# A change to a kernel

A Trainium2 kernel in Tile for eight cores. Each change is traced through the code before it is run; then its result is given, and at the end why.

## The inputs

From the reference program:

~~~python
kernel_name = 'mk_seq_postln_d1_jaxref_r8_ee95e3'
~~~

The reference program's inputs, by name, type and shape, before any split over the cores:

~~~text
L0_attn_x: bfloat16 [32, 256, 128]
L0_attn_ln_l_g: bfloat16 [128]
L0_attn_ln_l_b: bfloat16 [128]
L0_attn_ln_g_g: bfloat16 [128]
L0_attn_ln_g_b: bfloat16 [128]
L0_attn_wl_in: bfloat16 [384, 128]
L0_attn_bl_in: bfloat16 [384]
L0_attn_wl_out: bfloat16 [128, 128]
L0_attn_bl_out: bfloat16 [128]
L0_attn_wg_in: bfloat16 [384, 128]
L0_attn_bg_in: bfloat16 [384]
L0_attn_wg_out: bfloat16 [128, 128]
L0_attn_bg_out: bfloat16 [128]
L0_ffn_Wg: bfloat16 [128, 8]
L0_ffn_W1: bfloat16 [8, 128, 512]
L0_ffn_b1: bfloat16 [8, 512]
L0_ffn_W2: bfloat16 [8, 512, 128]
L0_ffn_b2: bfloat16 [8, 128]
~~~

## The kernel

This version passes the check below.

~~~python
from contextlib import ExitStack
from itertools import chain
import numpy as np
import ml_dtypes
import concourse.bass as bass
from concourse import mybir
BF = mybir.dt.bfloat16
F16 = mybir.dt.float16
F32 = mybir.dt.float32
ALU = mybir.AluOpType
ACT = mybir.ActivationFunctionType
U16 = mybir.dt.uint16
AX = mybir.AxisListType
PSUM = bass.MemoryType.PSUM
GRP = [list(range(8))]
EPS = 1e-5
CAP = 96
FCAP = CAP
SMAX = 1e18
NS = 8 * CAP
SC = 8 ** -0.5
def input_shard_spec():
    return {}
def kernel(tc, ins, outs):
    nc = tc.nc
    V, S, G, T, SY = nc.vector, nc.scalar, nc.gpsimd, nc.tensor, nc.sync
    x, out = ins["L0_attn_x"], outs[0]
    pid = nc.sync.partition_id()
    ar = np.arange
    ca = np.zeros((128, 832), np.uint16)
    def put(col, arr):
        u = np.ascontiguousarray(arr).view(np.uint16)
        ca[:, col:col + u.shape[1]] = u
    bfl = ml_dtypes.bfloat16
    put(0, np.eye(128).astype(bfl))
    put(160, (ar(128)[:, None] < ar(128)[None]).astype(bfl))
    put(288, (ar(128)[:, None] <= ar(128)[None]).astype(bfl))
    put(416, np.ones((128, 128), bfl))
    on = np.zeros((128, 4, 32), bfl)
    for j in range(4):
        on[:, j, 8 * j:8 * j + 8] = 1.0
    put(544, on.reshape(128, 128))
    f = np.zeros((128, 16), np.float32)
    for j in range(4):
        f[:, j] = (ar(128) % 32) // 8 == j
    f[:, 4:12] = 8 - ar(8)
    f[:, 12] = EPS
    f[:, 13] = ar(128)
    put(128, f)
    put(672, np.tile(float(CAP) * ar(8), (128, 1)).astype(bfl))
    put(704, (ar(128)[:, None] // 32 == (ar(128)[None] % 32) // 8).astype(bfl))
    dA = nc.inline_tensor(ca, name="cA")
    dio = nc.inline_tensor(np.tile(ar(8 * CAP), (128, 1)).astype(np.float16), name="cio")
    lt = np.zeros((8, 64), np.float32)
    for r in range(8):
        for q in range(8):
            lt[r, 8 * q:8 * q + 8] = float(q < r)
    dlt = nc.inline_tensor(lt, name="clt")
    with ExitStack() as st:
        ET = mybir.EngineType
        man = ExitStack()
        man.enter_context(tc.manual_schedule(engines={ET.PE, ET.Activation, ET.DVE}))
        cp = st.enter_context(tc.tile_pool(name="cp", bufs=1))
        wk = st.enter_context(tc.tile_pool(name="wk", bufs=2))
        apool = st.enter_context(tc.tile_pool(name="ap", bufs=8))
        gp = st.enter_context(tc.tile_pool(name="gp", bufs=3))
        psS = st.enter_context(tc.tile_pool(name="psS", bufs=2, space=PSUM))
        psA = st.enter_context(tc.tile_pool(name="psA", bufs=1, space=PSUM))
        psW = st.enter_context(tc.tile_pool(name="psW", bufs=3, space=PSUM))
        def W(shape=None, dt=F32):
            return psW.tile(shape or [128, 512], dt, tag="w", name="w")
        S.preload_act_table_set("natural_log_exp_and_others")
        xall = cp.tile([128, 4, 2, 128], BF, name="xall")
        xv = x.rearrange("(j r) (p h) d -> r p j (h d)", r=8, h=2)
        def ldx(a, b):
            SY.dma_start(out=xall[:, a:b, :, :].rearrange("p j h d -> p j (h d)"),
                         in_=xv[bass.ds(pid, 1), :, a:b, :].rearrange("o p j f -> (o p) j f"))
        kA = cp.tile([128, 832], U16, name="kA")
        wn = cp.tile([128, 8, 128], BF, name="wn")
        vecs = [cp.tile([5, 128], BF, name="vecA"), cp.tile([7, 128], BF, name="vecB")]
        def ldv(eng, which, row, key):
            n = 3 if key.endswith("_in") else 1
            eng.dma_start(out=vecs[which][row:row + n, :], in_=ins[key].rearrange("(a d) -> a d", d=128))
        S.dma_start(out=kA[:, 0:160], in_=dA[:, 0:160])
        S.dma_start(out=wn[:, 0:3, :], in_=ins["L0_attn_wg_in"].rearrange("(a p) d -> p a d", p=128))
        ldx(0, 1)
        ldv(G, 0, 3, "L0_attn_ln_g_g")
        ldv(G, 0, 4, "L0_attn_ln_g_b")
        ldv(G, 0, 0, "L0_attn_bg_in")
        ldx(1, 4)
        xloc = cp.tile([128, 128], BF, name="xloc")
        xlv = x.rearrange("(j r) s d -> r j s d", r=8)
        for j in range(4):
            SY.dma_start(out=xloc[32 * j:32 * j + 32, :],
                         in_=xlv[bass.ds(pid, 1), j, 0:32, :].rearrange("o s d -> (o s) d"))
        SY.dma_start(out=kA[:, 160:832], in_=dA[:, 160:832])
        SY.dma_start(out=wn[:, 4:7, :], in_=ins["L0_attn_wl_in"].rearrange("(a p) d -> p a d", p=128))
        SY.dma_start(out=wn[:, 3, :], in_=ins["L0_attn_wg_out"][:, :])
        SY.dma_start(out=wn[:, 7, :], in_=ins["L0_attn_wl_out"][:, :])
        ldv(G, 1, 0, "L0_attn_bl_in")
        ldv(G, 1, 3, "L0_attn_ln_l_g")
        ldv(G, 1, 4, "L0_attn_ln_l_b")
        ldv(G, 1, 5, "L0_attn_bg_out")
        ldv(G, 1, 6, "L0_attn_bl_out")
        wg = cp.tile([128, 8], BF, name="wg")
        G.dma_start(out=wg[:], in_=ins["L0_ffn_Wg"][:, :])
        w1 = cp.tile([128, 8, 512], BF, name="w1")
        SY.dma_start(out=w1[:], in_=ins["L0_ffn_W1"].rearrange("e h f -> h e f"))
        w1r = cp.tile([128, 8, 512], BF, name="w1r")
        SY.dma_start(out=w1r[:], in_=ins["L0_ffn_W1"][:, 127, :].partition_broadcast(128))
        io16 = cp.tile([128, 8 * CAP], F16, name="io16")
        SY.dma_start(out=io16[:], in_=dio[:, :])
        ltr = cp.tile([1, 64], F32, name="ltr")
        SY.dma_start(out=ltr[:], in_=dlt[bass.ds(pid, 1), :])
        w2 = cp.tile([128, 8, 4, 128], BF, name="w2")
        SY.dma_start(out=w2[:], in_=ins["L0_ffn_W2"].rearrange("e (c f) h -> f e c h", f=128))
        b2 = cp.tile([128, 8, 128], BF, name="b2")
        SY.dma_start(out=b2[:], in_=ins["L0_ffn_b2"][:, :].partition_broadcast(128))
        kb = kA[:].bitcast(BF)
        ident, triS, triI, ones = (kb[:, c:c + 128] for c in (0, 160, 288, 416))
        jmask = kb[:, 704:832]
        onesp = kb[:, 544:672]
        kf = kA[:, 128:160].bitcast(F32)
        mask4, wtie, epsc = kf[:, 0:4], kf[:, 4:12], kf[:, 12:13]
        pcol = kf[:, 13:14]
        erow = kb[0:1, 672:680]
        identf = cp.tile([128, 128], F32, name="identf")
        id16 = cp.tile([128, 128], F16, name="id16")
        on16 = cp.tile([128, 128], F16, name="on16")
        hot = cp.tile([128, 512], BF, name="hot")
        V.memset(hot[:], 0.0)
        def warm(n, w=512):
            p = W()
            for _ in range(n):
                T.matmul(p[:, 0:w], lhsT=hot[:, 0:128], rhs=hot[:, 0:w], start=True, stop=True)
        wT = cp.tile([128, 8, 128], BF, name="wT")
        def wprep(lo, hi, eng):
            pt = W([128, hi - lo, 128], BF)
            for a in range(lo, hi):
                T.transpose(pt[:, a - lo, :], wn[:, a, :], ident)
            eng(wT[:, lo:hi, :], pt[:])
        vpad = [cp.tile([128, 2, 544], BF, name=f"vpad{n}") for n in range(2)]
        locf = cp.tile([128, 4, 2, 128], F32, name="locf")
        for t in (vpad[0], vpad[1], locf):
            V.memset(t[:], 0.0)
        vcA = cp.tile([128, 5], F32, name="vcA")
        vcB = cp.tile([128, 7], F32, name="vcB")
        vbA = cp.tile([128, 5], BF, name="vbA")
        vbB = cp.tile([128, 7], BF, name="vbB")
        bo = cp.tile([128, 2], F32, name="bo")
        wgc = cp.tile([128, 8], F32, name="wgc")
        def vprep(which):
            n = 7 if which else 5
            vp = W([128, n], BF)
            T.transpose(vp[:], vecs[which][:], ident[0:n, 0:n])
            V.tensor_copy((vcB if which else vcA)[:], vp[:])
            V.tensor_copy((vbB if which else vbA)[:], vp[:])
        def bprep():
            pb = W([128, 2])
            T.matmul(pb[:, 0:1], lhsT=wT[:, 3, :], rhs=vbA[:, 2:3], start=True, stop=True)
            T.matmul(pb[:, 1:2], lhsT=wT[:, 7, :], rhs=vbB[:, 2:3], start=True, stop=True)
            V.tensor_tensor(out=bo[:], in0=pb[:], in1=vcB[:, 5:7], op=ALU.add)
            pg = W([128, 8])
            T.matmul(pg[:], lhsT=ones, rhs=wg[:], start=True, stop=True)
            V.scalar_tensor_tensor(out=wgc[:], in0=pg[:], scalar=-1.0 / 128, in1=wg[:], op0=ALU.mult, op1=ALU.add)
        def diag(t2):
            return t2[:, 0:544].rearrange("p (j x) -> p j x", x=136)[:, :, 0:128].rearrange(
                "p j (i y) -> p j i y", y=32)[:, :, :, 0:8]
        def vsrc(p2):
            return p2.rearrange("p (i j d) -> p j i d", i=4, j=4)
        def ln_mv(src_list, name):
            n = len(src_list)
            s6 = wk.tile([128, n, 6], F32, name=name + "s")
            mv = wk.tile([128, n, 2], F32, name=name + "m")
            for i, a in enumerate(src_list):
                V.bn_stats(s6[:, i, :], a)
            for i, a in enumerate(src_list):
                V.bn_aggr(mv[:, i, :], s6[:, i, :])
            return mv
        def ln_rs(mv, n, name):
            rs = wk.tile([128, n], F32, name=name + "r")
            S.activation(rs[:], mv[:, :, 1], ACT.Ln, bias=epsc)
            S.activation(rs[:], rs[:], ACT.Exp, scale=-0.5)
            return rs
        def qmask(eng, dst, src, lo=0, hi=4):
            for j in range(lo, hi):
                eng.tensor_scalar(out=dst[:, j, :], in0=src, scalar1=mask4[:, j:j + 1], scalar2=None, op0=ALU.mult)
        def norm(eng, out_, in_, mv, rs, i):
            eng.tensor_scalar(out=out_, in0=in_, scalar1=mv[:, i, 0:1], scalar2=rs[:, i:i + 1],
                              op0=ALU.subtract, op1=ALU.mult)
        def local():
            pt = W([128, 128], BF)
            T.transpose(pt[:], xhs[4][:, 0, :], ident)
            xT = wk.tile([128, 128], BF, name="lxT")
            V.tensor_scalar(out=xT[:], in0=pt[:], scalar1=vcB[:, 3:4], scalar2=vcB[:, 4:5], op0=ALU.mult, op1=ALU.add)
            x4 = wk.tile([128, 4, 4, 32], BF, name="lx4")
            V.tensor_copy(x4[:], xT[:].rearrange("p (b k) -> p b k", b=4).unsqueeze(2).to_broadcast([128, 4, 4, 32]))
            yield
            pq = W([128, 2, 128])
            T.matmul(pq[:, 0, :], lhsT=wT[:, 4, :], rhs=xT[:], start=True, stop=True)
            T.matmul(pq[:, 1, :], lhsT=wT[:, 5, :], rhs=xT[:], start=True, stop=True)
            pv = W([128, 4, 128])
            for b in range(4):
                T.matmul(pv[:, b, :], lhsT=x4[:, b, :, :].rearrange("p j k -> p (j k)"), rhs=wT[:, 6, :], start=True, stop=True)
            qs = wk.tile([128, 128], BF, name="lq")
            ks = wk.tile([128, 128], BF, name="lk")
            V.tensor_scalar(out=qs[:], in0=pq[:, 0, :], scalar1=vcB[:, 0:1], scalar2=None, op0=ALU.add)
            V.tensor_scalar(out=ks[:], in0=pq[:, 1, :], scalar1=vcB[:, 1:2], scalar2=None, op0=ALU.add)
            km = wk.tile([128, 4, 128], BF, name="lkm")
            qmask(V, km, ks[:])
            vb = wk.tile([128, 4, 128], BF, name="lvb")
            V.tensor_tensor(out=vb[:], in0=pv[:], in1=jmask.unsqueeze(1).to_broadcast([128, 4, 128]), op=ALU.mult)
            yield
            e = wk.tile([128, 4, 4, 32], F32, name="le")
            mx = wk.tile([128, 4, 4], F32, name="lmx")
            for h in range(2):
                sps = [W([128, 4, 32]) for _ in range(2)]
                for b in range(4):
                    for ii in range(2):
                        i = 2 * h + ii
                        T.matmul(sps[ii][32 * b:32 * b + 32, :, :], lhsT=qs[32 * i:32 * i + 32, 32 * b:32 * b + 32],
                                 rhs=km[32 * i:32 * i + 32, :, 32 * b:32 * b + 32], start=True, stop=True)
                for ii in range(2):
                    i = 2 * h + ii
                    V.tensor_reduce(mx[:, i, :], sps[ii][:], axis=AX.X, op=ALU.max)
                    V.tensor_tensor(out=e[:, i, :, :], in0=sps[ii][:], op=ALU.subtract,
                                    in1=mx[:, i, :].unsqueeze(2).to_broadcast([128, 4, 32]))
                yield
            S.activation(e[:], e[:], ACT.Exp, scale=SC)
            sm = wk.tile([128, 16], F32, name="lsm")
            ev = e[:].rearrange("p i j k -> p (i j) k")
            V.tensor_reduce(sm[:], ev, axis=AX.X, op=ALU.add)
            V.reciprocal(sm[:], sm[:])
            a = wk.tile([128, 16, 32], BF, name="la")
            V.tensor_tensor(out=a[:], in0=ev, in1=sm[:].unsqueeze(2).to_broadcast([128, 16, 32]), op=ALU.mult)
            yield
            pt = W([128, 4, 128], BF)
            for i in range(4):
                T.transpose(pt[:, i, :], a[:, 4 * i:4 * i + 4, :].rearrange("p j k -> p (j k)"), ident)
            aT = wk.tile([128, 4, 128], BF, name="laT")
            V.tensor_copy(aT[:], pt[:])
            yield
            op = W([128, 4, 32])
            for b in range(4):
                for i in range(4):
                    T.matmul(op[32 * i:32 * i + 32, b, :], lhsT=vb[:, b, 32 * i:32 * i + 32],
                             rhs=aT[:, i, 32 * b:32 * b + 32], start=(b == 0), stop=(b == 3))
            oT = wk.tile([128, 4, 32], BF, name="loT")
            V.tensor_copy(oT[:], op[:])
            yield
            pl = W([128, 128])
            T.matmul(pl[:], lhsT=wT[:, 7, :], rhs=oT[:].rearrange("p b q -> p (b q)"), start=True, stop=True)
            for b in range(4):
                V.tensor_scalar(out=locf[:, b, :, 0:16], in0=pl[:, 32 * b:32 * b + 32].rearrange("p (t h) -> p h t", h=2),
                                scalar1=bo[:, 1:2], scalar2=None, op0=ALU.add)
            yield
        def prep(j, B):
            xh = xhs[j]
            pt = W([128, 2, 128], BF)
            for h in range(2):
                T.transpose(pt[:, h, :], xh[:, h, :], ident)
            xT = wk.tile([128, 256], BF, name="xT")
            V.tensor_scalar(out=xT[:], in0=pt[:].rearrange("p h d -> p (h d)"), scalar1=vcA[:, 3:4],
                            scalar2=vcA[:, 4:5], op0=ALU.mult, op1=ALU.add)
            yield
            pq = W([128, 2, 256])
            T.matmul(pq[:, 0, :], lhsT=wT[:, 0, :], rhs=xT[:], start=True, stop=True)
            T.matmul(pq[:, 1, :], lhsT=wT[:, 1, :], rhs=xT[:], start=True, stop=True)
            qs = wk.tile([128, 256], BF, name="qs")
            ks = wk.tile([128, 256], BF, name="ks")
            V.tensor_scalar(out=qs[:], in0=pq[:, 0, :], scalar1=vcA[:, 0:1], scalar2=None, op0=ALU.add)
            qm = wk.tile([128, 4, 256], BF, name="qm")
            qmask(V, qm, qs[:], 0, 1)
            if j == 0:
                S.activation(ks[:], pq[:, 1, :], ACT.Identity, bias=vcA[:, 1:2])
            else:
                V.tensor_scalar(out=ks[:], in0=pq[:, 1, :], scalar1=vcA[:, 1:2], scalar2=None, op0=ALU.add)
            B.update(qm=qm, ks=ks)
            yield
            qmask(V, qm, qs[:], 1, 4 if j < 2 else 2)
            if j > 1:
                qmask(G, qm, qs[:], 2, 4)
            pv = W([128, 2, 128])
            for h in range(2):
                T.matmul(pv[:, h, :], lhsT=xT[:, 128 * h:128 * h + 128], rhs=wT[:, 2, :], start=True, stop=True)
            vpd = vpad[j % 2]
            for h in range(2):
                V.tensor_copy(diag(vpd[:, h, :]), vsrc(pv[:, h, :]))
            B.update(vpd=vpd)
            yield
        def sc_mm(t, ip):
            B, jj = Bs[t // 4], t % 4
            sp = psS.tile([128, 2, 512], F32, tag="S", name="s")
            for kt in range(2):
                for ii in range(2):
                    i = 2 * ip + ii
                    T.matmul(sp[:, ii, 256 * kt:256 * kt + 256],
                             lhsT=B["ks"][32 * i:32 * i + 32, 128 * kt:128 * kt + 128],
                             rhs=B["qm"][32 * i:32 * i + 32, jj, :], start=True, stop=True)
            return sp
        def sc_exp(t, sp):
            a = apool.tile([128, 2, 512], BF, tag="a", name="a")
            S.activation(a[:], sp[:], ACT.Exp, scale=SC)
            ats.setdefault(t, []).append(a)
        def av(t):
            B, jj = Bs[t // 4], t % 4
            if jj == 0:
                B["o"] = psA.tile([128, 2, 256], F32, tag="A", name="o")
            o, vpd, at = B["o"], B["vpd"], ats.pop(t)
            for kt in range(2):
                for which in range(2):
                    for i in range(4):
                        if which == 0:
                            l = vpd[:, kt, 128 * jj + 32 * i:128 * jj + 32 * i + 32]
                        else:
                            l = onesp[:, 32 * jj:32 * jj + 32]
                        T.matmul(o[32 * i:32 * i + 32, which, :], lhsT=l,
                                 rhs=at[i // 2][:, i % 2, 256 * kt:256 * kt + 256],
                                 start=(jj == 0 and kt == 0 and which == 0),
                                 stop=(jj == 3 and kt == 1 and which == 1))
        srng = cp.tile([128, 2, 4], F32, name="srng")
        def post(j, B, x1f, x1a, lgs, mxs, gate, check=True):
            o = B["o"]
            if check:
                sc_ = wk.tile([128, 256], F32, name="ssum")
                V.tensor_copy(sc_[:], o[:, 1, :])
                V.tensor_reduce(srng[:, 0, j:j + 1], sc_[:], axis=AX.X, op=ALU.max)
                V.tensor_reduce(srng[:, 1, j:j + 1], sc_[:], axis=AX.X, op=ALU.min)
            rc = wk.tile([128, 256], F32, name="rc")
            S.activation(rc[:], o[:, 1, :], ACT.Ln)
            S.activation(rc[:], rc[:], ACT.Exp, scale=-1.0)
            oT = wk.tile([128, 256], BF, name="oT")
            V.tensor_tensor(out=oT[:], in0=o[:, 0, :], in1=rc[:], op=ALU.mult)
            yield
            py = W([128, 2, 128])
            T.matmul(py[:].rearrange("p h t -> p (h t)"), lhsT=wT[:, 3, :], rhs=oT[:], start=True, stop=False)
            for h in range(2):
                T.matmul(py[:, h, :], lhsT=xall[:, j, h, :], rhs=ident, start=False, stop=(h == 1))
            yT = wk.tile([128, 2, 128], F32, name="yT")
            V.scalar_tensor_tensor(out=yT[:].rearrange("p h t -> p (h t)"), in0=py[:].rearrange("p h t -> p (h t)"),
                                   scalar=bo[:, 0:1], in1=locf[:, j, :, :].rearrange("p h t -> p (h t)"),
                                   op0=ALU.add, op1=ALU.add)
            yield
            y = W([128, 2, 128])
            lg = W([128, 2, 8])
            for h in range(2):
                T.matmul(lg[:, h, :], lhsT=yT[:, h, :], rhs=wgc[:], start=True, stop=True)
            for h in range(2):
                T.transpose(y[:, h, :], yT[:, h, :], identf[:])
            V.tensor_reduce(mxs, lg[:], axis=AX.X, op=ALU.max)
            V.tensor_tensor(out=lgs, in0=lg[:], in1=mxs.unsqueeze(2).to_broadcast([128, 2, 8]), op=ALU.subtract)
            yield
            mv = ln_mv([y[:, h, :] for h in range(2)], "l1")
            yield
            rs = ln_rs(mv, 2, "l1")
            for h in range(2):
                norm(V, x1f[:, h, :], y[:, h, :], mv, rs, h)
            V.tensor_copy(x1a[:, :, 0:127], x1f[:, :, 0:127])
            yield
            ex = wk.tile([128, 2, 8], F32, name="ex")
            for h in range(2):
                S.activation(ex[:, h, :], lgs[:, h, :], ACT.Exp, scale=rs[:, h:h + 1])
            V.tensor_reduce(gate, ex[:], axis=AX.X, op=ALU.add)
            V.reciprocal(gate, gate)
            yield
        run = cp.tile([128, 8], F32, name="run")
        G.tensor_scalar(out=run[:], in0=kb[:, 672:680], scalar1=-1.0, scalar2=None, op0=ALU.mult)
        mst = [{} for _ in range(4)]
        cmax = cp.tile([1, 4], F32, name="cmax")
        fl = cp.tile([1, 2], F32, name="fl")
        fli = cp.tile([1, 1], mybir.dt.int32, name="fli")
        def front(j, x1f, x1a, lgs, gate):
            M, tail = mst[j], j >= 1
            t = gp.tile([128, 2, 8], F32, name="t1")
            V.scalar_tensor_tensor(out=t[:], in0=lgs[:], scalar=0.0, op0=ALU.is_ge, op1=ALU.mult,
                                   in1=wtie.unsqueeze(1).to_broadcast([128, 2, 8]))
            m = gp.tile([128, 2], F32, name="m1")
            V.tensor_reduce(m[:], t[:], axis=AX.X, op=ALU.max)
            oh = gp.tile([128, 2, 8], BF, name="oh")
            V.tensor_tensor(out=oh[:], in0=t[:], in1=m[:].unsqueeze(2).to_broadcast([128, 2, 8]), op=ALU.is_equal)
            yield
            rk = W([128, 4, 8])
            if j == 3:
                bad = gp.tile([128, 2, 4], BF, name="bad", bufs=1)
                V.tensor_scalar(out=bad[:, 0, :], in0=srng[:, 0, :], scalar1=SMAX, scalar2=None, op0=ALU.is_le)
                V.tensor_scalar(out=bad[:, 1, :], in0=srng[:, 1, :], scalar1=1.0 / SMAX, scalar2=None, op0=ALU.is_ge)
                T.matmul(rk[:, 3, :], lhsT=ones, rhs=bad[:].rearrange("p a j -> p (a j)"), start=True, stop=True)
            nc_ = 16 if j == 3 else 8
            a, b = oh[:, 0, :], oh[:, 1, :]
            for h in range(2):
                terms = [(triI if h else triS, a), (triS, b), (ones[0:1, :], erow)]
                for n, (l, r_) in enumerate(terms):
                    T.matmul(rk[:, h, :], lhsT=l, rhs=r_, start=(n == 0), stop=(n == 2))
            T.matmul(rk[:, 2, :], lhsT=ones, rhs=a, start=True, stop=False)
            T.matmul(rk[:, 2, :], lhsT=ones, rhs=b, start=False, stop=True)
            t2 = gp.tile([128, 2, 8], F32, name="t2")
            V.tensor_tensor(out=t2[:], in0=rk[:, 0:2, :], in1=oh[:], op=ALU.mult)
            dest = gp.tile([128, 2], F32, name="dest")
            V.tensor_reduce(dest[:], t2[:], axis=AX.X, op=ALU.add)
            cnt = gp.tile([128, 16], BF, name="cnt")
            V.tensor_copy(cnt[:, 0:nc_], rk[:].rearrange("p a e -> p (a e)")[:, 16:16 + nc_])
            P = gp.tile([128, 2, NS], BF, name="P")
            for i in range(2):
                V.tensor_scalar(out=P[:, i, :], in0=io16[:], scalar1=dest[:, i:i + 1], scalar2=None, op0=ALU.is_equal)
            r = gp.tile([128, 2, 8], F32, name="r")
            V.tensor_copy(r[:], rk[:, 0:2, :])
            dg = gp.tile([128, 2, 128], F16, name="dg")
            for i in range(2):
                V.tensor_scalar(out=dg[:, i, :], in0=id16[:], scalar1=dest[:, i:i + 1], scalar2=None, op0=ALU.mult)
            ev = gp.tile([1, 8, nc_], BF, name=f"ev{j}", bufs=1)
            with tc.collective(replica_groups=GRP, shared_outs=[ev[:]], sems=1) as cc:
                (sem,) = cc.sems
                cc.remote_dma_broadcast_einops(ev[:], cnt[0:1, 0:nc_], remote_sem=sem, repeat="R p f -> S p R f")
                cc.wait_inc(sem, 16, acquire=[ev[:]])
            yield
            xs = gp.tile([128, NS], BF, name="xs")
            for hf in range(2):
                p = W([128, NS // 2])
                for i in range(2):
                    T.matmul(p[:], lhsT=x1a[:, i, :], rhs=P[:, i, NS // 2 * hf:NS // 2 * (hf + 1)],
                             start=(i == 0), stop=(i == 1))
                if tail:
                    S.copy(xs[:, NS // 2 * hf:NS // 2 * (hf + 1)], p[:])
                else:
                    V.tensor_copy(xs[:, NS // 2 * hf:NS // 2 * (hf + 1)], p[:])
                yield
            pd = W([CAP, 256])
            T.matmul(pd[:], lhsT=on16[:, 0:CAP], rhs=dg[:].rearrange("p a t -> p (a t)"), start=True, stop=True)
            db = gp.tile([CAP, 256], F16, name="db")
            V.tensor_scalar(out=db[:], in0=pd[:], scalar1=pcol[0:CAP, :], scalar2=None, op0=ALU.subtract)
            PT = gp.tile([CAP, 8, 2, 128], BF, name="PT")
            for e in range(8):
                V.tensor_scalar(out=PT[:, e, :, :].rearrange("p a t -> p (a t)"), in0=db[:],
                                                             scalar1=float(CAP * e), scalar2=None, op0=ALU.is_equal)
            M.update(oh=oh, r=r, ev=ev, xs=xs, PT=PT, x1f=x1f, gate=gate)
            yield
        def capu(j):
            M = mst[j]
            ev = M["ev"]
            two = gp.tile([1, 2, 8, 8], BF, name="two")
            V.tensor_copy(two[:, 0, :, :], ev[:, :, 0:8])
            V.tensor_tensor(out=two[:, 1, :, :], in0=ev[:, :, 0:8], op=ALU.mult, in1=ltr[:].rearrange("p (r f) -> p r f", r=8))
            yield
            V.tensor_reduce(cmax[:, j:j + 1], ev[:, :, 0:8], axis=AX.XY, op=ALU.max)
            if j == 3:
                V.tensor_reduce(fl[:, 0:1], cmax[:], axis=AX.X, op=ALU.max)
                V.tensor_scalar(out=fl[:, 0:1], in0=fl[:, 0:1], scalar1=float(FCAP), scalar2=None, op0=ALU.is_gt)
                V.tensor_reduce(fl[:, 1:2], ev[:, :, 8:16], axis=AX.XY, op=ALU.min)
                V.tensor_scalar(out=fl[:, 1:2], in0=fl[:, 1:2], scalar1=127.5, scalar2=None, op0=ALU.is_lt)
                V.tensor_tensor(out=fli[:], in0=fl[:, 0:1], in1=fl[:, 1:2], op=ALU.add)
            pc = W([128, 2, 8, 8])
            T.matmul(pc[:].rearrange("p a r f -> p (a r f)"), lhsT=ones[0:1, :], rhs=two[:].rearrange("p a r f -> p (a r f)"),
                     start=True, stop=True)
            tp = gp.tile([128, 2, 8], F32, name="tp")
            V.tensor_reduce(tp[:], pc[:].rearrange("p a r f -> p a f r"), axis=AX.X, op=ALU.add)
            base = gp.tile([128, 8], F32, name="base")
            V.tensor_tensor(out=base[:], in0=run[:], in1=tp[:, 1, :], op=ALU.add)
            V.tensor_tensor(out=run[:], in0=run[:], in1=tp[:, 0, :], op=ALU.add)
            r = M["r"]
            V.tensor_tensor(out=r[:], in0=r[:], op=ALU.add, in1=base[:].unsqueeze(1).to_broadcast([128, 2, 8]))
            t3 = gp.tile([128, 2, 8], F32, name="t3")
            V.scalar_tensor_tensor(out=t3[:], in0=r[:], scalar=1023.5, in1=M["oh"][:], op0=ALU.is_lt, op1=ALU.mult)
            keep = gp.tile([128, 2], F32, name="keep")
            V.tensor_reduce(keep[:], t3[:], axis=AX.X, op=ALU.add)
            V.tensor_tensor(out=keep[:], in0=keep[:], in1=M["gate"][:], op=ALU.mult)
            M["keep"] = keep
            yield
        def ffn(j):
            M, tail = mst[j], j >= 1
            xs, PT = M["xs"], M["PT"]
            hid = gp.tile([128, 8, 4, CAP], BF, name="hid")
            ys = gp.tile([CAP, 8, 128], BF, name="ys")
            def w1mm(p, e):
                for c in range(4):
                    T.matmul(p[:, CAP * c:CAP * c + CAP], lhsT=w1[:, e, 128 * c:128 * c + 128],
                             rhs=xs[:, CAP * e:CAP * e + CAP], start=True, stop=True)
            if j < 2:
                for e in range(8):
                    p = W()
                    w1mm(p, e)
                    if e % 2 == 0 or (tail and e != 3):
                        S.activation(hid[:, e, :, :].rearrange("p a c -> p (a c)"), p[:, 0:4 * CAP], ACT.Relu)
                    else:
                        V.tensor_scalar(out=hid[:, e, :, :].rearrange("p a c -> p (a c)"), in0=p[:, 0:4 * CAP],
                                        scalar1=0.0, scalar2=None, op0=ALU.max)
                    yield
            else:
                for q in range(4):
                    p = psS.tile([128, 2, 512], F32, tag="S", name="sw")
                    for k in range(2):
                        w1mm(p[:, k, :], 2 * q + k)
                    h_ = hid[:, 2 * q:2 * q + 2, :, :].rearrange("p e a c -> p e (a c)")
                    if q == 2:
                        V.tensor_scalar(out=h_, in0=p[:, :, 0:4 * CAP], scalar1=0.0, scalar2=None, op0=ALU.max)
                    else:
                        S.activation(h_, p[:, :, 0:4 * CAP], ACT.Relu)
                    yield
            pp = psS.tile([128, 2, 512], F32, tag="S", name="sy") if j >= 2 else None
            for q in range(2):
                p = W([CAP, 4, 128])[:] if j < 2 else pp[0:CAP, q, :].rearrange("p (e d) -> p e d", e=4)
                if tail:
                    T.matmul(p.rearrange("p e d -> p (e d)"), lhsT=ones[0:1, 0:CAP],
                             rhs=b2[0:1, 4 * q:4 * q + 4, :].rearrange("p e d -> p (e d)"), start=True, stop=False)
                for k in range(4):
                    e = 4 * q + k
                    for c in range(4):
                        T.matmul(p[:, k, :], lhsT=hid[:, e, c, :], rhs=w2[:, e, c, :], start=(c == 0 and not tail),
                                 stop=(c == 3 and (k == 3 or not tail)))
                if tail and q:
                    S.copy(ys[:, 4 * q:4 * q + 4, :], p)
                elif tail:
                    V.tensor_copy(ys[:, 4 * q:4 * q + 4, :], p)
                else:
                    V.tensor_tensor(out=ys[:, 4 * q:4 * q + 4, :], in0=p, in1=b2[0:CAP, 4 * q:4 * q + 4, :], op=ALU.add)
                yield
            pm = W([128, 2, 128])
            x2 = gp.tile([128, 2, 128], F32, name="x2")
            for i in range(2):
                for e in range(8):
                    T.matmul(pm[:, i, :], lhsT=PT[:, e, i, :], rhs=ys[:, e, :], start=(e == 0), stop=(e == 7))
            for i in range(2):
                V.scalar_tensor_tensor(out=x2[:, i, :], in0=pm[:, i, :], scalar=M["keep"][:, i:i + 1],
                                       in1=M["x1f"][:, i, :], op0=ALU.mult, op1=ALU.add)
            yield
            mv = ln_mv([x2[:, i, :] for i in range(2)], "l2")
            yield
            rs = ln_rs(mv, 2, "l2")
            fin = gp.tile([128, 2, 128], BF, name="fin")
            for i in range(2):
                norm(V, fin[:, i, :], x2[:, i, :], mv, rs, i)
            every = gp.tile([128, 8, 256], BF, name="every")
            with tc.collective(replica_groups=GRP, shared_outs=[every[:]], sems=1) as cc:
                (sem,) = cc.sems
                cc.remote_dma_broadcast_einops(every[:], fin[:].rearrange("p a d -> p (a d)"), remote_sem=sem,
                                               repeat="R p f -> S p R f")
                cc.wait_inc(sem, 16, acquire=[every[:]])
            SY.dma_start(out=out[8 * j:8 * j + 8].rearrange("r (p h) d -> p r (h d)", h=2), in_=every[:])
            yield
        def w1prep():
            for e in range(8):
                (V if e % 2 else G).tensor_tensor(out=w1[:, e, :], in0=w1[:, e, :], in1=w1r[:, e, :], op=ALU.subtract)
                yield
            SY.dma_start(out=w1[127:128, :, :], in_=ins["L0_ffn_b1"][:, :].unsqueeze(0))
            yield
        def adv(g, n=1):
            for _ in range(n):
                next(g, None)
        def one(fn):
            fn()
            yield
        groups = [(j, 1, CAP) for j in range(4)]
        gt = {}
        for g, (j0, nb, cap) in enumerate(groups):
            nt = 2 * nb
            x1f = gp.tile([128, nt, 128], F32, name=f"x1f{g}", bufs=1)
            x1a = gp.tile([128, nt, 128], BF, name=f"x1a{g}", bufs=1)
            lgs = gp.tile([128, nt, 8], F32, name=f"lgs{g}", bufs=1)
            mxs = gp.tile([128, nt], F32, name=f"mxs{g}", bufs=1)
            gate = gp.tile([128, nt], F32, name=f"gate{g}", bufs=1)
            G.memset(x1a[:, :, 127:128], 1.0)
            for q in range(nb):
                s_ = slice(2 * q, 2 * q + 2)
                gt[j0 + q] = (x1f[:, s_, :], x1a[:, s_, :], lgs[:, s_, :], mxs[:, s_], gate[:, s_])
            gt["g", g] = (g, x1f, x1a, lgs, gate)
        Bs = [{} for _ in range(4)]
        ats = {}
        xhs = [cp.tile([128, 2, 128], BF, name=f"xh{j}") for j in range(5)]
        def stats(src, dst, name, nv):
            mv = ln_mv(src, name)
            yield
            rs = ln_rs(mv, len(src), name)
            yield
            for i in range(len(src)):
                norm(V if i < nv else G, dst[i], src[i], mv, rs, i)
            yield
        def xsrc(js):
            return ([xall[:, j, h, :] for j in js for h in range(2)],
                    [xhs[j][:, h, :] for j in js for h in range(2)])
        st0 = stats(*xsrc([0]), "l0", 2)
        st1 = stats(*xsrc([1]), "l1x", 0)
        sr, ds = xsrc([2, 3])
        st2 = stats([xloc[:]] + sr, [xhs[4][:, 0, :]] + ds, "la", 1)
        preps = [prep(j, Bs[j]) for j in range(4)]
        posts = [post(j, Bs[j], *gt[j]) for j in range(4)]
        fronts = [front(*gt["g", g]) for g in range(4)]
        caps = [capu(j) for j in range(4)]
        ffns = [ffn(j) for j in range(4)]
        loc, w1p = local(), w1prep()
        plan = {}
        def at(t, g, n=1):
            plan.setdefault(t, []).append((g, n))
        at(0, st2, 2)
        at(0, one(lambda: wprep(3, 8, V.tensor_copy)))
        at(0, one(lambda: vprep(1)))
        at(0, preps[1], 1)
        at(1, preps[1], 1)
        at(1, loc)
        at(2, preps[1], 9)
        at(2, one(bprep))
        at(2, loc)
        at(3, loc, 2)
        at(4, loc)
        at(5, loc)
        at(6, loc)
        at(7, loc, 9)
        for t in range(3, 8):
            at(t, w1p, 2)
        for j in (2, 3):
            for k in range(3):
                at(4 * j - 5 + k, preps[j])
        for t, n in ((7, 1), (8, 1), (9, 1), (10, 2)):
            at(t, posts[0], n)
        for t, g, n in ((9, posts[1], 1), (10, posts[1], 1), (11, posts[1], 1), (12, posts[1], 2),
                        (11, fronts[0], 2), (12, fronts[0], 3), (12, ffns[0], 1), (13, caps[0], 1), (13, ffns[0], 4),
                        (13, posts[2], 1), (14, caps[0], 1), (14, ffns[0], 4), (14, fronts[1], 2), (14, posts[2], 1),
                        (15, fronts[1], 3), (15, ffns[0], 9), (15, posts[2], 1), (15, caps[1], 1),
                        (16, posts[2], 2), (16, ffns[1], 2), (16, caps[1], 1)):
            at(t, g, n)
        warm(9)
        adv(st0)
        adv(st1)
        adv(st0)
        wprep(0, 3, S.copy)
        vprep(0)
        adv(st0)
        adv(st1, 2)
        warm(1)
        adv(preps[0])
        warm(2)
        adv(preps[0])
        warm(2)
        s0 = sc_mm(0, 0)
        sc_exp(0, s0)
        s0 = sc_mm(0, 1)
        sc_exp(0, s0)
        adv(preps[0])
        adv(st2)
        warm(2)
        man.close()
        G.tensor_copy(identf[:], ident)
        G.tensor_copy(id16[:], ident)
        G.memset(on16[:], 1.0)
        man.enter_context(tc.manual_schedule(engines={ET.SP}))
        lagged = {2: (0,), 3: (1,), 4: (2, 3), 6: (4,), 7: (5,), 8: (6, 7), 10: (8,), 11: (9,), 12: (10, 11),
                  14: (12, 13), 15: (14,), 16: (15,)}
        for t in range(17):
            n = t + 1
            if n < 16:
                s0 = sc_mm(n, 0)
            for u in lagged.get(t, ()):
                av(u)
            if t and t % 4 == 0:
                with tc.high_priority():
                    adv(posts[t // 4 - 1])
            if n < 16:
                sc_exp(n, s0)
                s0 = sc_mm(n, 1)
                sc_exp(n, s0)
            for g, k in plan.get(t, []):
                adv(g, k)
            if t == 0:
                warm(2)
            if t % 4 > 1:
                o = Bs[(t - 1) // 4]["o"]
                for _ in range(2 if t < 4 else 1):
                    T.matmul(o[:].rearrange("p a q -> p (a q)"), lhsT=hot[:, 0:128], rhs=hot[:], start=False, stop=False)
        for g, n in ((fronts[2], 2), (posts[3], 1), (ffns[1], 2), (posts[3], 1), (fronts[2], 3), (ffns[1], 2),
                     (posts[3], 1), (caps[2], 1), (ffns[1], 2), (posts[3], 2), (caps[2], 1), (fronts[3], 2), (ffns[1], 1),
                     (ffns[2], 2), (fronts[3], 2), (ffns[1], 9), (ffns[2], 1), (fronts[3], 1), (caps[3], 1), (ffns[2], 1),
                     (ffns[3], 1), (ffns[2], 1), (ffns[3], 1), (ffns[2], 1), (ffns[3], 1), (caps[3], 1), (ffns[2], 1),
                     (ffns[3], 2), (ffns[2], 9), (ffns[3], 9)):
            adv(g, n)
        man.close()
        def core_safe(B):
            qm, ks, vpd = B["qm"], B["ks"], B["vpd"]
            o = psA.tile([128, 2, 256], F32, tag="A", name="of")
            for jj in range(4):
                for i in range(4):
                    at_ = wk.tile([128, 2, 256], BF, name="fat")
                    for hq in range(2):
                        sp = W([128, 256])
                        T.matmul(sp[:], lhsT=qm[32 * i:32 * i + 32, jj, 128 * hq:128 * hq + 128],
                                 rhs=ks[32 * i:32 * i + 32, :], start=True, stop=True)
                        nm = wk.tile([128, 1], F32, name="fnm")
                        V.tensor_reduce(nm[:], sp[:], axis=AX.X, op=ALU.max)
                        sub = wk.tile([128, 256], F32, name="fsub")
                        V.tensor_scalar(out=sub[:], in0=sp[:], scalar1=nm[:], scalar2=None, op0=ALU.subtract)
                        a = wk.tile([128, 256], BF, name="fa")
                        S.activation(a[:], sub[:], ACT.Exp, scale=SC)
                        pt = W([128, 2, 128], BF)
                        for kt in range(2):
                            T.transpose(pt[:, kt, :], a[:, 128 * kt:128 * kt + 128], ident)
                        V.tensor_copy(at_[:, :, 128 * hq:128 * hq + 128], pt[:])
                    for kt in range(2):
                        for which in range(2):
                            l = vpd[:, kt, 128 * jj + 32 * i:128 * jj + 32 * i + 32] if which == 0 else onesp[:, 32 * jj:32 * jj + 32]
                            T.matmul(o[32 * i:32 * i + 32, which, :], lhsT=l, rhs=at_[:, kt, :],
                                     start=(jj == 0 and kt == 0 and which == 0), stop=(jj == 3 and kt == 1 and which == 1))
            B["o"] = o
        def moe_safe(j, x1f, x1a, lgs, mxs, gate, fout):
            t = gp.tile([128, 2, 8], F32, name="t1")
            V.scalar_tensor_tensor(out=t[:], in0=lgs, scalar=0.0, op0=ALU.is_ge, op1=ALU.mult,
                                   in1=wtie.unsqueeze(1).to_broadcast([128, 2, 8]))
            m = gp.tile([128, 2], F32, name="m1")
            V.tensor_reduce(m[:], t[:], axis=AX.X, op=ALU.max)
            oh = gp.tile([128, 2, 8], BF, name="oh")
            V.tensor_tensor(out=oh[:], in0=t[:], in1=m[:].unsqueeze(2).to_broadcast([128, 2, 8]), op=ALU.is_equal)
            rk = W([128, 3, 8])
            a, b = oh[:, 0, :], oh[:, 1, :]
            for h in range(2):
                T.matmul(rk[:, h, :], lhsT=triI if h else triS, rhs=a, start=True, stop=False)
                T.matmul(rk[:, h, :], lhsT=triS, rhs=b, start=False, stop=True)
            T.matmul(rk[:, 2, :], lhsT=ones, rhs=a, start=True, stop=False)
            T.matmul(rk[:, 2, :], lhsT=ones, rhs=b, start=False, stop=True)
            r = gp.tile([128, 2, 8], F32, name="r")
            V.tensor_tensor(out=r[:], in0=rk[:, 0:2, :], op=ALU.add, in1=run[:].unsqueeze(1).to_broadcast([128, 2, 8]))
            V.tensor_tensor(out=run[:], in0=run[:], in1=rk[:, 2, :], op=ALU.add)
            w = gp.tile([128, 2, 8], F32, name="t3")
            V.scalar_tensor_tensor(out=w[:], in0=r[:], scalar=1023.5, in1=oh[:], op0=ALU.is_lt, op1=ALU.mult)
            V.tensor_tensor(out=w[:], in0=w[:], in1=gate.unsqueeze(2).to_broadcast([128, 2, 8]), op=ALU.mult)
            pt = W([128, 2, 128], BF)
            for h in range(2):
                T.transpose(pt[:, h, :], x1a[:, h, :], ident)
            xt = wk.tile([128, 256], BF, name="fxt")
            V.tensor_copy(xt[:], pt[:].rearrange("p h t -> p (h t)"))
            x2 = gp.tile([128, 2, 128], F32, name="x2")
            V.tensor_copy(x2[:], x1f)
            for e in range(8):
                hid = wk.tile([128, 4, 256], BF, name="fhid")
                for c2 in range(2):
                    p = W([128, 2, 256])
                    for c in range(2):
                        T.matmul(p[:, c, :], lhsT=w1[:, e, 256 * c2 + 128 * c:256 * c2 + 128 * c + 128], rhs=xt[:],
                                 start=True, stop=True)
                    S.activation(hid[:, 2 * c2:2 * c2 + 2, :], p[:], ACT.Relu)
                py = W([128, 2, 128])
                for h in range(2):
                    T.matmul(py[:, h, :], lhsT=ones[0:1, :], rhs=b2[0:1, e, :], start=True, stop=False)
                    for c in range(4):
                        T.matmul(py[:, h, :], lhsT=hid[:, c, 128 * h:128 * h + 128], rhs=w2[:, e, c, :], start=False, stop=(c == 3))
                for h in range(2):
                    V.scalar_tensor_tensor(out=x2[:, h, :], in0=py[:, h, :], scalar=w[:, h, e:e + 1], in1=x2[:, h, :],
                                           op0=ALU.mult, op1=ALU.add)
            mv = ln_mv([x2[:, i, :] for i in range(2)], "l2")
            rs = ln_rs(mv, 2, "l2")
            for i in range(2):
                norm(V, fout[:, j, i, :], x2[:, i, :], mv, rs, i)
        flag = nc.values_load(fli[0:1, 0:1], min_val=0, max_val=2)
        with tc.If(flag > 0):
            V.memset(run[:], 0.0)
            xg = x.rearrange("(g j) (p h) d -> g p j (h d)", j=4, h=2)
            xlg = x.rearrange("(g j) s d -> g j s d", j=4)
            og = out.rearrange("(g j) (p h) d -> g p j (h d)", j=4, h=2)
            with tc.For_i(0, 8, 1) as g:
                SY.dma_start(out=xall[:].rearrange("p j h d -> p j (h d)"),
                             in_=xg[bass.ds(g, 1), :, :, :].rearrange("o p j f -> (o p) j f"))
                for j in range(4):
                    SY.dma_start(out=xloc[32 * j:32 * j + 32, :],
                                 in_=xlg[bass.ds(g, 1), j, 0:32, :].rearrange("o s d -> (o s) d"))
                sr, ds = xsrc([0, 1, 2, 3])
                for _ in stats([xloc[:]] + sr, [xhs[4][:, 0, :]] + ds, "lf", 9):
                    pass
                for _ in local():
                    pass
                fout = gp.tile([128, 4, 2, 128], BF, name="fout", bufs=1)
                for j in range(4):
                    B = {}
                    for _ in prep(j, B):
                        pass
                    core_safe(B)
                    for _ in post(j, B, *gt[j], check=False):
                        pass
                    moe_safe(j, *gt[j], fout)
                SY.dma_start(out=og[bass.ds(g, 1), :, :, :].rearrange("o p j f -> (o p) j f"),
                             in_=fout[:].rearrange("p j h d -> p j (h d)"))
~~~

## The check

Each version is built for the chip and then run in the instruction-level simulator with its race detector on. The run must end, and the outputs must be finite and agree with the reference within bounds. A version can fail by a data race, a semaphore race, a deadlock, NaN or inf, wrong values, a read of memory that it has not written, or a refusal by the build. The simulator fills memory that was never written with NaN and refuses most reads of bytes that still belong to an earlier tile. Tile gives a tile its slot at its first write; tiles of one tag take their slots in the order in which the code first writes them, while other ready work may be reordered; a deadlock over slots is found when the kernel is built.

## Change 1, to the kernel above

~~~diff
--- before.py
+++ after.py
@@ -319,13 +319,23 @@
                                  start=(jj == 0 and kt == 0 and which == 0),
                                  stop=(jj == 3 and kt == 1 and which == 1))
         srng = cp.tile([128, 2, 4], F32, name="srng")
+        G.memset(srng[:], 1.0)
+        smx = cp.tile([128, 256], F32, name="smx")
+        smn = cp.tile([128, 256], F32, name="smn")
         def post(j, B, x1f, x1a, lgs, mxs, gate, check=True):
             o = B["o"]
             if check:
                 sc_ = wk.tile([128, 256], F32, name="ssum")
                 V.tensor_copy(sc_[:], o[:, 1, :])
-                V.tensor_reduce(srng[:, 0, j:j + 1], sc_[:], axis=AX.X, op=ALU.max)
-                V.tensor_reduce(srng[:, 1, j:j + 1], sc_[:], axis=AX.X, op=ALU.min)
+                if j == 0:
+                    G.tensor_copy(smx[:], sc_[:])
+                    G.tensor_copy(smn[:], sc_[:])
+                else:
+                    G.tensor_tensor(out=smx[:], in0=smx[:], in1=sc_[:], op=ALU.max)
+                    G.tensor_tensor(out=smn[:], in0=smn[:], in1=sc_[:], op=ALU.min)
+                if j == 3:
+                    V.tensor_reduce(srng[:, 0, 0:1], smx[:], axis=AX.X, op=ALU.max)
+                    V.tensor_reduce(srng[:, 1, 0:1], smn[:], axis=AX.X, op=ALU.min)
             rc = wk.tile([128, 256], F32, name="rc")
             S.activation(rc[:], o[:, 1, :], ACT.Ln)
             S.activation(rc[:], rc[:], ACT.Exp, scale=-1.0)
@@ -355,7 +365,7 @@
             rs = ln_rs(mv, 2, "l1")
             for h in range(2):
                 norm(V, x1f[:, h, :], y[:, h, :], mv, rs, h)
-            V.tensor_copy(x1a[:, :, 0:127], x1f[:, :, 0:127])
+            (G if j <= 1 else V).tensor_copy(x1a[:, :, 0:127], x1f[:, :, 0:127])
             yield
             ex = wk.tile([128, 2, 8], F32, name="ex")
             for h in range(2):
@@ -430,7 +440,7 @@
             V.tensor_scalar(out=db[:], in0=pd[:], scalar1=pcol[0:CAP, :], scalar2=None, op0=ALU.subtract)
             PT = gp.tile([CAP, 8, 2, 128], BF, name="PT")
             for e in range(8):
-                V.tensor_scalar(out=PT[:, e, :, :].rearrange("p a t -> p (a t)"), in0=db[:],
+                (V if j or e % 2 else G).tensor_scalar(out=PT[:, e, :, :].rearrange("p a t -> p (a t)"), in0=db[:],
                                                              scalar1=float(CAP * e), scalar2=None, op0=ALU.is_equal)
             M.update(oh=oh, r=r, ev=ev, xs=xs, PT=PT, x1f=x1f, gate=gate)
             yield
~~~

### Trace

1. Hunks in order.
(a) `G.memset(srng[:], 1.0)` and two new `cp` tiles, `smx` and `smn`, each [128, 256] F32, or 1024 bytes per partition.
(b) In `post` with `check`, the two per-j DVE reductions of `sc_` into column j become a running maximum and minimum on GpSimd. At j == 3 two DVE reductions write `srng[:, 0, 0:1]` and `srng[:, 1, 0:1]`.
(c) The copy of `x1f` into `x1a[:, :, 0:127]` moves to GpSimd for j of 0 and 1.
(d) The `PT` compares for j == 0 and e of 0, 2, 4, 6 move to GpSimd.
No semaphore, PSUM tile or shape changes.

2. Who writes `srng` before it is read? `front(3)` reads all four columns: `in0=srng[:, 0, :]` and `in0=srng[:, 1, :]`. The old code wrote column j at each post. Now columns 1 to 3 of both rows get only the memset, and column 0 gets memset followed by the j == 3 reductions. The memset covers all of [128, 2, 4], so no unwritten byte is read. The memset on GpSimd and the later write on DVE overlap, and Tile tracks that write-after-write on the tile and emits the wait. The memset is emitted early, where `engines={ET.PE, ET.Activation, ET.DVE}` are manual and GpSimd is not. The existing `G.memset(x1a[:, :, 127:128], 1.0)` is likewise a GpSimd write emitted there and read later on other engines.

3. Does the flag keep its meaning? Columns 1 to 3 hold 1.0. `1.0 <= SMAX` gives 1, and `1.0 >= 1.0 / SMAX` gives 1. The ones matmul over 128 partitions then gives 128 for those six entries. Column 0 holds the largest and smallest sum over all four j, so its test is the conjunction of the four old tests. With ordinary data all eight entries are 128, which BF16 holds exactly. `ev[:, :, 8:16]` has minimum 128, not below 127.5, so `fl[:, 1:2]` is 0. The fallback is entered in the same cases as before, at least for finite sums.

4. Is the running maximum seeded before it is read? Trips: post 0 starts at t = 4 through `adv(posts[t // 4 - 1])`, post 1 at t = 8, post 2 at t = 12 and post 3 at t = 16. At j = 0, `G.tensor_copy(smx[:], sc_[:])` and the `smn` copy write all 256 columns. At j = 1, `in0=smx[:]` reads them. At j = 3 the update occurs, and then the DVE reduction reads `smx`. Code order is therefore seed, three updates, reduction. Read-after-write and write-after-read dependencies on both tiles keep that order through any reordering by the scheduler.

5. Can consecutive GpSimd instructions see stale bytes? The Trainium skill's GPSIMD page warns that consecutive Pool instructions do not synchronise the eight cores, so a read of partitions written by another core needs a wait. Here each update reads and writes the same partitions, elementwise, so core k touches only its own 16. The in-place form has identical input and output addresses, so no shifted overlap arises. DVE and GpSimd do share a port pair, but the SBUF page makes that a lock, affecting time only.

6. `sc_` lifetime: tag `ssum` in `wk` has two slots, 0 for j = 0 and 2, 1 for j = 1 and 3. The DVE copy of j = 2 must wait for two GpSimd reads of j = 0, which need only that copy to have run. Could this close a cycle? Those reads depend on the DVE copy of j = 0 alone. The reads of j = 1 need the j = 0 writes of `smx` and `smn`, which are earlier in code. Every edge points forward in code order. In this region the manual schedule is `engines={ET.SP}`, so neither DVE nor GpSimd is pinned to a conflicting order. PSUM tile `o` is still read by `V.tensor_copy(sc_[:], o[:, 1, :])`; no GpSimd instruction gains a PSUM operand. The release of the single `psA` slot has the same readers.

7. GpSimd and collectives: could a GpSimd instruction queued behind a collective wait be needed by a peer before that wait can finish? Front j sends `cnt`, which needs `oh`, the rank matmuls and, at j == 3, `bad`. `bad` of front 3 now depends on GpSimd updates, and code order places `posts[3]`'s first step, at t = 16, before front 3. Earlier collectives, those of fronts 0 to 2 and of `ffn(0)`, have no need of those updates. All eight cores run one program, so a wait on an earlier collective needs only earlier sends from each peer, and these in turn need only earlier work. Which queue `cc.wait_inc` occupies is not printed; the forward edges leave no visible cycle either way.

8. Operand legality. `sc_`, `smx`, `smn`, `x1f`, `x1a`, `db` and `PT` are all SBUF tiles. The copy on GpSimd from F32 to BF16 is a conversion of the kind `G.tensor_copy(identf[:], ident)` does in reverse. `G.tensor_tensor` already runs in `w1prep`; the new ops are `ALU.max` and `ALU.min`, F32 throughout. `G.tensor_scalar` already runs in `qmask` and `norm`; the new op is `is_equal` with an F32 immediate, F16 in and BF16 out, on partitions 0 to 95. The Trainium skill gives no list of ALU ops by engine; GpSimd is described as doing elementwise add, mul and max slowly, and nothing printed makes a compare illegal. This remains the small build risk.

9. Values of `PT`. `db` holds integers from dest minus the partition, within about −95 to 767 for in-range ranks, exact in F16. Constants for even e are 0, 192, 384 and 576. An exact compare gives 0 or 1 on either engine. Even slices go to GpSimd, odd slices to DVE, and they are disjoint bytes of one tile. Its first write is now on GpSimd at e = 0; the tag order of `PT` (0, 1, 2, then 3 reusing the slot of 0) is unchanged. The slot returns once `ffn(0)`'s matmuls finish, and `ffns[0]` is run out at t = 15 while `fronts[3]` writes `PT` after the loop.

10. The `x1a` copy: GpSimd writes columns 0:127, and column 127 has its memset of 1.0. Readers are the `xs` matmuls in `front`, ordered by Tile after both. `x1f` was written by DVE `norm` just before, and that cross-engine edge is tracked. In the fallback, `post(..., check=False)` skips `sc_` but runs the GpSimd copy for j = 0 and 1 within the `For_i`; GpSimd already works in that loop through `qmask(G, ...)`.

11. Space: growth is 2048 bytes per partition. A rough sum gives `cp` near 52 KiB, `wk` twice 21, `ap` 16 and `gp` three times 24 plus about 8. That is about 190 KiB against roughly 208 KiB usable, so the limit is not close.

12. Weighing: no unwritten read, cycle or unordered pair was found. The riskiest new access is `front(3)` reading untouched columns of `srng`, closed by `G.memset(srng[:], 1.0)`. The remaining doubt is GpSimd acceptance of `min` and `is_equal`, and any unseen behaviour of the collective waits on that queue. The forecast is that the version passes.

Verdict before the run: it passes the check (chance of passing: 88 in 100).

### Result

The version was refused by the build.

~~~text
AssertionError: tensor_tensor on nc.gpsimd: max with in0 dt.float32, in1 dt.float32 and out dt.float32 has no Pool-engine datapath: with a floating-point out the Pool engine runs only pow, or add, subtract and mult on floating-point inputs (neuron-cc: NCC_IBIR766 "the Pool engine only supports pow/add/subtract/mult for float TensorTensor", or NCC_IXCG966 / NCC_IXCG083 when in0 is a 32- or 64-bit integer); use nc.vector.tensor_tensor
~~~

## Trying a fix

Step 8's new ops on `G.tensor_tensor`, `ALU.max` and `ALU.min` with F32 throughout, are what the message refuses, naming `max` with in0, in1 and out dt.float32. The Pool engine there runs only pow, add, subtract and mult. The `smn` line has the same slip; both updates need the Vector engine.

~~~diff
--- before.py
+++ after.py
@@ -332,6 +332,6 @@
                     G.tensor_copy(smn[:], sc_[:])
                 else:
-                    G.tensor_tensor(out=smx[:], in0=smx[:], in1=sc_[:], op=ALU.max)
-                    G.tensor_tensor(out=smn[:], in0=smn[:], in1=sc_[:], op=ALU.min)
+                    V.tensor_tensor(out=smx[:], in0=smx[:], in1=sc_[:], op=ALU.max)
+                    V.tensor_tensor(out=smn[:], in0=smn[:], in1=sc_[:], op=ALU.min)
                 if j == 3:
                     V.tensor_reduce(srng[:, 0, 0:1], smx[:], axis=AX.X, op=ALU.max)
~~~

`nc.vector` takes both ops, and the running maximum and minimum remain, seeded by the GpSimd copies at j == 0. The cross-engine edge from seed to first update is tracked, and the space total stays the same. The build stopped at the first refused line, so the `is_equal` of `G.tensor_scalar` on `PT`, F16 in and BF16 out, could be a hidden second refusal. The message limits only tensor_tensor, so passing is likelier. Chance of passing: 83 in 100.

The patched version passed the check.

The run confirms that the check takes both updates on the Vector engine, and that `is_equal` of `G.tensor_scalar` in `PT`, feared in the forecast, is not refused. The patch cures the fault for the check. It gives up the GpSimd place of the two updates and keeps the seeding copies, the `x1a` copy and the compares there. The patched version was not run on a chip.

## Why change 1 failed

The rule comes from the message: in a two-tensor operation with a floating-point output, the Pool engine runs only pow, or add, subtract and mult on floating-point inputs. Before the change, `V.tensor_reduce` took the maximum and minimum on the Vector engine, outside that rule. The build stops in the first step of `post(1, ...)`, since `post(0, ...)` issues only copies; the `ALU.min` line is not reached.

On a chip. The build refuses this version, so no program exists and nothing reaches a chip.

The trace in hindsight. Step 8 went wrong. It saw that "the new ops are `ALU.max` and `ALU.min`, F32 throughout" and still rated this a "small build risk", reasoning from the absence of a rule. The only printed `G.tensor_tensor` in the passing kernel, in `w1prep`, uses `ALU.subtract`, which vouches for that operation alone. The Trainium skill's GPSIMD page does list "Elementwise add/mul/max on a tile" as merely slower there, which points the other way; the message overrules it for this float form.

Step 12 named `min` and `is_equal` as the doubt and left out `max`, the one refused. The `is_equal` doubt is settled by the patched version, which keeps the `PT` compares on GpSimd and passes.

Step 5 closed the in-place update by the same-core argument, which did not matter to this result. Step 7 left the queue of `cc.wait_inc` open; by default it executes nothing and holds no engine.

Step 10 named only the `xs` matmuls as readers of `x1a` and left out the transposes of `x1a` in `moe_safe`. That slip does not bear on the result.

To carry over. When a two-tensor operation moves from the Vector engine to GpSimd, check the ALU operation itself for its dtypes: by the message, a floating-point output allows only pow, or add, subtract and mult on floating-point inputs, there. An earlier `G.tensor_tensor` with another operation proves nothing about `max` or `min`.
